# A change to a kernel

A Trainium2 kernel in raw Bass. Each change is traced through the code before it is run; then its result is given, and at the end why.

## The inputs

The reference program's inputs, by name, type and shape:

~~~text
L0_attn_x: float32 [1, 2048, 128]
L0_attn_W_in: float32 [128, 288]
L0_attn_w_conv: float32 [4, 1, 288]
L0_attn_b_conv: float32 [288]
L0_attn_theta: float32 [1, 1, 32, 4, 4]
L0_attn_decay_slopes: float32 [28]
L0_attn_anchor_slopes: float32 [4]
L0_attn_score_scale: float32 [32]
L0_attn_deriv_logits: float32 [3]
L0_attn_norm_scale: float32 [32]
L0_attn_W_re: float32 [16, 4]
L0_attn_W_im: float32 [16, 4]
L0_attn_W_out: float32 [128, 128]
L0_ffn_router_w: float32 [64, 128]
L0_ffn_correction_bias: float32 [64]
L0_ffn_up_w: float32 [64, 128, 64]
L0_ffn_down_w: float32 [64, 64, 128]
L0_ffn_shared_up_w: float32 [128, 256]
L0_ffn_shared_down_w: float32 [256, 128]
L0_c: float32 [1, 128]
L0_wmod: float32 [128, 768]
L1_attn_Wqa: float32 [128, 64]
L1_attn_Wqb: float32 [64, 128]
L1_attn_Wkva: float32 [128, 32]
L1_attn_Wkvb: float32 [32, 64]
L1_attn_Wout: float32 [128, 128]
L1_attn_bout: float32 [128]
L1_ffn_w_router: float32 [128, 8]
L1_ffn_w_gating: float32 [128, 8]
L1_ffn_w_gate: float32 [8, 128, 512]
L1_ffn_w_up: float32 [8, 128, 512]
L1_ffn_w_down: float32 [8, 512, 128]
L1_c: float32 [1, 128]
L1_wmod: float32 [128, 768]
~~~

## The kernel

This version passes the check below. Parts that the changes do not touch are left out, as marked.

~~~python
from contextlib import ExitStack
import concourse.bass as bass
from concourse import mybir
F32 = mybir.dt.float32
BF16 = mybir.dt.bfloat16
F32R = mybir.dt.float32r
ALU = mybir.AluOpType
ACT = mybir.ActivationFunctionType
AX_X = mybir.AxisListType.X
P = 128
T = 2048
D = 128
NT = T // P
CW = 512
NC = T // CW
TPC = CW // P
K0, H0, M0 = 32, 4, 4
TAPS = 4
E0, I0, ISH = 64, 64, 256
NG0, GE0, TOPG, TOPK = 8, 8, 4, 8
GP = 4
NPAIR = E0 // 2
NLOAD = NPAIR // GP
NSH = ISH // P
EH = E0 // 2
NCB = 3 * EH
LOOK = 3
NBUF = LOOK + 1
H1, G1, HD = 16, 4, 8
QL, KVL = 64, 32
HPG = H1 // G1
PRODUCTS = ((0, 0), (0, 1), (1, 0), (1, 1), (0, 2), (2, 0))
NPART = 3
KROWS = len(PRODUCTS) * HD
MROWS = KROWS + 2
STRIP = 64
NITEM = NC * G1
E1, F1 = 8, 512
FT = F1 // P
TURN = 6.283185
HALF_PI = 1.5707963267948966
INV_2PI = 0.15915494309189535
ROUND = 12582912.0
BIG = 1.0e30
EPS = 1e-5
def attention_schedule():
    steps = [(n, j) for n in range(NITEM) for j in range(TPC * (n // G1 + 1))]
    first = {}
    for k, (n, _) in enumerate(steps):
        first.setdefault(n, k)
    scores = []
    for n in range(NITEM):
        c = n // G1
        blocks = [("scores", t, u) for t in range(TPC * c, TPC * c + TPC) for u in range(c)]
        blocks += [("diag", 0, 0), ("below3", 0, 0), ("below12", 0, 0)]
        for k, (what, t, u) in enumerate(blocks):
            scores += [(what, n, t, u, i) for i in range(HPG)]
            if c < NC - 1 and (len(blocks) - 1 - k) < HPG - 1:
                scores.append(("stack", -1, c + 1, n % G1, k + HPG - 1 - len(blocks)))
            if k == 0 and n > 0:
                scores.append(("maxima", n - 1))
    scores.append(("maxima", NITEM - 1))
    end = {n: max(k for k, x in enumerate(scores) if x[1] == n and x[0] != "maxima") + 1 for n in range(NITEM)}
    slots = [scores[:end[1]]]
    done = end[1]
    late = {}
    for n in range(NITEM):
        s = first[n] + TPC * (n // G1 + 1)
        late.setdefault(s + 1, []).append(("out", n))
        if n % G1 == G1 - 1:
            late.setdefault(s + 2, []).append(("turned", n // G1))
            late.setdefault(s + 3, []).append(("product", n // G1))
    for k in range(len(steps)):
        rate = 0
        for n in range(2, NITEM):
            if first[n] - 3 >= k:
                want = min(end[n] + HPG + 1, len(scores)) - done
                rate = max(rate, -(-want // (first[n] - 2 - k)))
        here = scores[done:done + rate]
        done += len(here)
        slots.append(here + late.pop(k, []))
    assert done == len(scores)
    tail = [x for k in sorted(late) for x in late[k]]
    return steps, slots, tail
def adaln_two_layers(nc, A, out):
    ctx = ExitStack()
    with ctx:
        def sb(name, shape, dt=F32):
            return ctx.enter_context(nc.sbuf_tensor(name, shape, dt))
        def sem(name):
            return ctx.enter_context(nc.semaphore(name))
        xt = sb("xt", [P, NT, D])
        xn = sb("xn", [P, NT, D])
        PAD = TAPS - 1
# ... lines 95 to 125 left out
        AW = 40800
        PW0 = 12288
        PW1 = 22528
        with nc.sbuf_tensor("arena_a", [P, PW1], F32) as arena_a:
# ... lines 130 to 132 left out
        ps = ctx.enter_context(nc.psum_tensor("ps", [P, 8, CW], F32))
# ... lines 134 to 180 left out
        scores = take([NT, E0])
# ... lines 182 to 197 left out
        VTAIL = AW - NT * G1 * 32
        ETAIL = VTAIL - G1 * 3 * NPART * P // 2
# ... lines 200 to 214 left out
        mx = take([2, HPG, TPC, 8])
        nmx = take([HPG * TPC])
        nrow = take([2, P], BF16)
# ... lines 218 to 242 left out
        cw_dram = nc.dram_tensor("expert_weights", [E1, T], F32).ap()
# ... lines 244 to 255 left out
        ld_nm = [sem(f"ld_nm{g}") for g in range(G1)]
# ... lines 257 to 338 left out
        stack_mm = sem("stack_mm")
        stack_ready = sem("stack_ready")
        v_mm = sem("v_mm")
        v_ready = sem("v_ready")
        rope_done = sem("rope_done")
        split_ready = sem("split_ready")
        slot_mm = sem("slot_mm")
        slot_read = sem("slot_read")
        nm_ready = sem("nm_ready")
        p2_mm = sem("p2_mm")
# ... lines 349 to 365 left out
        ffn_u = sem("ffn_u")
        ffn_silu = sem("ffn_silu")
        ffn_prod = sem("ffn_prod")
        ffn_hi = sem("ffn_hi")
        ffn_lo = sem("ffn_lo")
        ffn_down = sem("ffn_down")
        y1_ready = sem("y1_ready")
        y1_tr = sem("y1_tr")
        out_ready = sem("out_ready")
        STEPS, SLOTS, LAST_SLOTS = attention_schedule()
        NFIRST = len(SLOTS[0])
        PRE = 3 * G1
        STACKS = [(c, g, kind) for c in range(NC) for g in range(G1) for kind in range(3)]
        def slot_bank(m):
            return m % 2 if m < NFIRST else (0, 1, 7)[m % 3]
        ORDER = [x for part in SLOTS for x in part] + LAST_SLOTS
        READ = {}
        for what in ORDER:
            READ[what] = 1 + sum(1 for x in READ if (x[0] == "stack") == (what[0] == "stack"))
        def slot_before(m):
            same = [k for k in range(m) if slot_bank(k) == slot_bank(m)]
            return ORDER[same[-1]] if same else None
        NITEM0 = min(k for k, x in enumerate(SLOTS[0]) if x[1] == 1 or x[0] == "maxima")
        HALF = GP * NC
        MU = 2 * GP * NC
        assert MU == 2 * FT * NC
        N_IT0 = NLOAD // 2
        N_IT1 = E1 // 2
        def up0(slot, part, pair):
            return wsp0[:, slot, part, pair * P:(pair + 1) * P]
        def down0(slot, part, pair):
            return wsp0[:, slot, part, GP * P + pair * P:GP * P + (pair + 1) * P]
        def w1(slot, part, which, ft):
            return wsp1[:, slot, part, which * F1 + ft * P:which * F1 + (ft + 1) * P]
        def comb_bank(c):
            return 2 - 2 * (c % 2)
        def piece(n):
            return slice(n * CW, (n + 1) * CW)
        def tiles(c):
            return range(TPC * c, TPC * c + TPC)
        def chunk(c):
            return slice(c * CW, (c + 1) * CW)
        col = {n: i for i, n in enumerate(
            "c0 c1 sc0 sc1 bval bgate bs ssb ss slope nabs esl usl dsl msl rsl lsl zsl sp nsd".split())}
        def tc(name, n=1, parts=P):
            return tiny[0:parts, col[name]:col[name] + n]
        theta_c = tiny[:, 20:24]
        theta_n = tiny[:, 24:28]
# ... lines 414 to 424 left out
        def _(sp):
# ... lines 426 to 443 left out
            def by_head(dst, lo, n, src):
                sp.dma_start(dst[H0 * lo:H0 * (lo + n), :],
                             src.rearrange("(k h b) -> k h b", h=1, b=1).broadcast_to([n, H0, 1]))\
                  .then_inc(ld_small, 16)
# ... lines 448 to 469 left out
            def load0(slot, n):
                sp.dma_start(wslot[:, slot, 0:GP * P].rearrange("p (e f) -> p e f", f=I0),
                             up_v[:, bass.ds(2 * GP * n, 2 * GP), :]).then_inc(ld_w0[slot], 16)
                sp.dma_start(wslot[:, slot, GP * P:2 * GP * P].rearrange("p (n d) -> p n d", d=D),
                             down_v[:, bass.ds(GP * n, GP), :]).then_inc(ld_w0[slot], 16)
# ... lines 475 to 498 left out
            def load1(slot, e):
                for which in range(2):
                    sp.dma_start(wslot[:, slot, which * F1:(which + 1) * F1],
                                 w1_views[which][bass.ds(e, 1), :, :].rearrange("a p n -> (a p) n"))\
                      .then_inc(ld_w1[slot], 16)
                sp.dma_start(wslot[:, slot, 2 * F1:3 * F1].rearrange("p (n d) -> p n d", d=D),
                             w1_views[2][bass.ds(e, 1), :, :, :].rearrange("a p n d -> (a p) n d"))\
                  .then_inc(ld_w1[slot], 16)
            sp.wait_ge(moe_down, N_IT0 * MU)
            sp.dma_start(ropec, A["ropec"]).then_inc(ld_rope, 16)
            sp.dma_start(ropes, A["ropes"]).then_inc(ld_rope, 16)
            sp.dma_start(ropek, A["ropek"].rearrange("p (a t) -> p a t", a=2)).then_inc(ld_rope, 16)
            for slot in range(2):
                load1(slot, slot)
            def maxima_rows(n):
                c, g = n // G1, n % G1
                sp.wait_ge(slot_read, READ["maxima", n])
                for s in range(2):
                    sp.dma_start(qst[KROWS + s:P:STRIP, g, c].rearrange("p a t -> p (a t)"),
                                 nrow[s * HPG * TPC:(s + 1) * HPG * TPC, n % 2, :]).then_inc(ld_nm[g], 16)
            for n in range(NITEM):
                maxima_rows(n)
            sp.wait_ge(cwT_ready, 1)
            sp.dma_start(cw_dram, cwT[0:E1, :]).then_inc(st_cw, 16)
            sp.wait_ge(st_cw, 16)
            def load_cwb(slot, e):
                sp.dma_start(cwb[:, slot, :], cw_dram[bass.ds(e, 1), :].broadcast_to([P, T]))\
                  .then_inc(ld_cwb[slot], 16)
            load_cwb(1, 1)
# ... lines 528 to 565 left out
        def _(pe):
            mm = nc.tensor.matmul
            def norm(i, after=lambda c: None):
                for c in range(NC):
                    pe.wait_ge(ln_xn, i * NC + c + 1)
                    if c == 0 and i == 0:
                        pe.wait_ge(ld_const, 32)
                    if c >= 2:
                        pe.wait_ge(ln_h, i * NC + c - 1)
                    for k, t in enumerate(tiles(c)):
                        last = nc.tensor.transpose(ps[:, c % 2, k * P:(k + 1) * P], xn[:, t, :], ident[:, :])
                    last.then_inc(ln_tr, 1)
                    after(c)
# ... lines 579 to 586 left out
            norm(0)
            def project(bank, grp, c, done):
                for k in range(TAPS):
                    last = mm(ps[:, bank, :], wfold[:, k, grp, :], hT[:, c * CW + k:c * CW + k + CW],
                              start=(k == 0), stop=(k == TAPS - 1))
                last.then_inc(done, 1)
            pe.wait_ge(fold_ready, 3)
            pe.wait_ge(pad_zero, 1)
            pe.wait_ge(mod_ready, 1)
            def values0(c):
                if c >= 1:
                    pe.wait_ge(xv_ready, c)
                project(4, 0, c, zv_mm)
            def gates0(c):
                if c >= 1:
                    pe.wait_ge(gate_ready, c)
                project(5, 1, c, zg_mm)
# ... lines 604 to 626 left out
            def out0(c):
                pe.wait_ge(yg_ready, c + 1)
                if c == 0:
                    pe.wait_ge(wo_ready, 1)
                pe.wait_ge(zs_lin, NC)
                if c >= 2:
                    pe.wait_ge(x1_ready, c - 1)
                for k, t in enumerate(tiles(c)):
                    last = mm(ps[:, 2 + c % 2, k * P:(k + 1) * P], yg[:, t * P:(t + 1) * P], wo0[:, :],
                              start=True, stop=True)
                last.then_inc(o0_mm, 1)
# ... lines 638 to 650 left out
            def route0(c):
                pe.wait_ge(ln_h, 1 * NC + c + 1)
                for t in tiles(c):
                    last = mm(ps[:, 4 + t // 8, (t % 8) * E0:(t % 8 + 1) * E0],
                              hT[:, PAD + t * P:PAD + (t + 1) * P], rwT[:, :], start=True, stop=True)
                last.then_inc(lg_mm, 1)
            norm(1, lambda c: route0(c - 1) if c else None)
            route0(NC - 1)
            def rhs(c):
                return hT[:, PAD + c * CW:PAD + (c + 1) * CW]
            pe.wait_ge(ld_sel, 48)
            def shared_up(n):
                if n >= 2:
                    pe.wait_ge(sh_hid, n - 1)
                mm(ps[:, n % 2, :], wsh[:, 0, (n // NC) * P:(n // NC + 1) * P], rhs(n % NC),
                   start=True, stop=True).then_inc(sh_up, 1)
            def shared_down(n):
                pe.wait_ge(sh_hid, n + 1)
                if n == 0:
                    pe.wait_ge(sig_ready, 1)
                mm(ps[:, 4 + n % NC, :], wsh[:, 1, (n // NC) * P:(n // NC + 1) * P], hid[:, n % 2, :],
                   start=(n < NC), stop=False).then_inc(sh_down, 1)
            NSU = NSH * NC
# ... lines 674 to 702 left out
            def three(bank, w, x, start, stop):
                mm(bank, w(0), x(0), start=start, stop=False)
                mm(bank, w(0), x(1), start=False, stop=False)
                return mm(bank, w(1), x(0), start=False, stop=stop)
# ... lines 707 to 719 left out
            def sum0(n0, k, last_one):
                pair, c = k // NC, k % NC
                pe.wait_ge(moe_lo, n0 + (k + 1))
                three(ps[:, 4 + c, :], lambda i: down0((pair // GP) % 2, i, pair % GP),
                      lambda i: hid0[:, k % NBUF, i, :], False, last_one).then_inc(moe_down, 1)
# ... lines 725 to 746 left out
            def queries(c):
                pe.wait_ge(ln_h, 2 * NC + c + 1)
                if c == 0:
                    pe.wait_ge(x2_ready, NC)
                if c >= 2:
                    pe.wait_ge(rope_done, 2 * (c - 1))
                b = 4 - 2 * (c % 2)
                mm(ps[:, b, :], wq[:, 0, :], rhs(c), start=True, stop=True)
                mm(ps[:, b + 1, :], wq[:, 1, :], rhs(c), start=True, stop=True).then_inc(q_mm, 1)
            def keys(c):
                pe.wait_ge(ln_h, 2 * NC + c + 1)
                mm(ps[32 * c:32 * c + 32, 6, :], wkv[:, 0, :], rhs(c), start=True, stop=True,
                   tile_position=(0, 32 * c))
                mm(ps[32 * c:32 * c + 32, 7, :], wkv[:, 1, :], rhs(c), start=True, stop=True,
                   tile_position=(0, 32 * c)).then_inc(k_mm, 1)
            def values_all():
                pe.wait_ge(rope_done, 6)
                for t in range(NT):
                    last = mm(ps[:, 4, t * 32:(t + 1) * 32], hT[:, PAD + t * P:PAD + (t + 1) * P], wkv[:, 2, :],
                              start=True, stop=True)
                last.then_inc(v_mm, 1)
            def after_turn(c):
                if c >= 1:
                    if c <= 2:
                        queries(c - 1)
                    keys(c - 1)
            def stack(e, b):
                c, g, kind = STACKS[e]
                r = slice(0, P) if kind else slice(32 * c, 32 * c + 32)
                for a in range(NPART):
                    last = mm(b, spread[r, g, kind, a, :], (q3[:, c, a, :] if kind else k3[r, a, :]),
                              start=(a == 0), stop=(a == NPART - 1))
                return last
            def stacks_before():
                pe.wait_ge(ld_e, 16)
                pe.wait_ge(ksplit_ready, 1)
                for e in range(PRE):
                    if e == 1:
                        pe.wait_ge(split_ready, 1)
                    if e >= 2:
                        pe.wait_ge(stack_ready, e - 1)
                    stack(e, ps[:, 6 + e % 2, :]).then_inc(stack_mm, 1)
            slot_at = [0]
            def slot(what):
                m = slot_at[0]
                slot_at[0] += 1
                old = slot_before(m)
                if old and old[0] == "stack":
                    pe.wait_ge(stack_ready, PRE + READ[old])
                elif old:
                    pe.wait_ge(slot_read, READ[old])
                b = ps[:, slot_bank(m), :]
                if what[0] == "stack":
                    e = PRE + READ[what] - 1
                    pe.wait_ge(split_ready, STACKS[e][0] + 1)
                    stack(e, b).then_inc(stack_mm, 1)
                    return
                if what[0] in ("scores", "diag", "below3", "below12"):
                    _, n, t, u, i = what
                    c, g = n // G1, n % G1
                    pe.wait_ge(stack_ready, 3 * (n + 1))
                    r = slice(STRIP * (i % 2), STRIP * (i % 2) + KROWS)
                    def pairs(at_, tq, k0, kw, stop=True):
                        return mm(b[:, at_:at_ + kw], qst[r, g, tq // TPC, i // 2, tq % TPC * P:(tq % TPC + 1) * P], kst[r, g, k0:k0 + kw],
                                  start=True, stop=stop, skip_group_check=not stop)
                    if what[0] == "scores":
                        last = pairs(0, t, u * CW, CW)
                    elif what[0] == "below3":
                        last = pairs(0, TPC * c + 3, c * CW, 3 * P)
                    elif what[0] == "below12":
                        pairs(0, TPC * c + 1, c * CW, P)
                        last = pairs(P, TPC * c + 2, c * CW, 2 * P)
                    else:
                        for k in range(TPC):
                            pairs(k * P, TPC * c + k, c * CW + k * P, P, stop=False)
                        last = mm(b, identb[:, :], maskqk[:, :].unsqueeze(1).broadcast_to([P, TPC, P]),
                                  start=False, stop=True, skip_group_check=True)
                elif what[0] == "maxima":
                    pe.wait_ge(nm_ready, what[1] + 1)
                    last = nc.tensor.transpose(b[0:2 * HPG * TPC, 0:P // 2].bitcast(BF16),
                                               nm2.rearrange("p s n -> p (s n)"), identb[:, :])
                elif what[0] == "out":
                    n = what[1]
                    pe.wait_ge(o_copy, n + 1)
                    for k in range(TPC):
                        last = nc.tensor.transpose(b[:, k * P:(k + 1) * P], oT[:, n % 2, k * P:(k + 1) * P],
                                                   ident[:, :])
                elif what[0] == "turned":
                    c = what[1]
                    pe.wait_ge(slot_read, READ["out", c * G1 + G1 - 1])
                    for k, t in enumerate(tiles(c)):
                        last = nc.tensor.transpose(b[:, k * P:(k + 1) * P], otok[:, t, :], ident[:, :])
                else:
                    c = what[1]
                    pe.wait_ge(slot_read, READ["turned", c])
                    for k in range(TPC):
                        last = mm(b[:, k * P:(k + 1) * P], oTT[:, c % 2, k * P:(k + 1) * P], wo1[:, :],
                                  start=True, stop=True)
                last.then_inc(slot_mm, 1)
            def sum_scores(s, pair):
                n, j = STEPS[s]
                c, g = n // G1, n % G1
                off = max(0, j - TPC * c) * P
                if s >= 1:
                    pe.wait_ge(p2_exp, 2 * s + pair - 1)
                full = off + P if j >= TPC * c else off
                def part(i, lo, hi, stop):
                    r = slice(STRIP * i, STRIP * i + MROWS)
                    return mm(ps[:, 2 + 2 * pair + i, lo:hi], kst[r, g, j * P:(j + 1) * P],
                              qst[r, g, c, pair, lo:hi], start=True, stop=stop)
                if full > off:
                    for i in range(2):
                        part(i, off, full, False)
                    for i in range(2):
                        last = mm(ps[:, 2 + 2 * pair + i, off:full], identb[:, :], maskkq[:, :], start=False, stop=True)
                if full < CW:
                    for i in range(2):
                        last = part(i, full, CW, True)
                last.then_inc(p2_mm, 1)
            def values(s):
                n, j = STEPS[s]
                c, g = n // G1, n % G1
                off = max(0, j - TPC * c) * P
                pe.wait_ge(p2_exp, 2 * s + 2)
                if j == 0 and n >= 1:
                    pe.wait_ge(o_copy, n)
                for i in range(HPG):
                    last = mm(ps[32 * i:32 * i + 32, 6, off:CW], vaug[:, j, g, :],
                              probs[:, s % 2, i, off:CW], start=(j == 0), stop=(j == TPC * c + TPC - 1),
                              tile_position=(0, 32 * i))
                last.then_inc(pv_mm, 1)
# ... lines 878 to 880 left out
            stacks_before()
            for what in SLOTS[0][:NITEM0]:
                slot(what)
            queries(3)
            values_all()
            for what in SLOTS[0][NITEM0:]:
                slot(what)
            pe.wait_ge(v_ready, 1)
            pe.wait_ge(rope_done, 2 * NC)
            for s, (n, j) in enumerate(STEPS):
                beside = SLOTS[s + 1]
                if j == 0:
                    pe.wait_ge(ld_nm[n % G1], 32 * (n // G1 + 1))
                cuts = [0, (len(beside) + 3) // 4, (len(beside) + 1) // 2, len(beside)]
                sum_scores(s, 0)
                for what in beside[cuts[0]:cuts[1]]:
# ... lines 897 to 902 left out
                for what in beside[cuts[2]:cuts[3]]:
                    slot(what)
            values(len(STEPS) - 1)
            for what in LAST_SLOTS:
                slot(what)
            def route1(c):
                pe.wait_ge(ln_h, 3 * NC + c + 1)
                for t in tiles(c):
                    last = mm(ps[:, 2, t * 2 * E1:(t + 1) * 2 * E1], hT[:, PAD + t * P:PAD + (t + 1) * P], wr1[:, :],
                              start=True, stop=True)
                last.then_inc(lg1_mm, 1)
# ... lines 914 to 916 left out
            for c in range(NC):
                for k, t in enumerate(tiles(c)):
                    last = mm(ps[:, 4 + c, k * P:(k + 1) * P], cw[:, t, 0:1].broadcast_to([P, P]), ident[:, :],
                              is_transpose=True, start=True, stop=True)
# ... lines 921 to 926 left out
            def look1(k, n0, w_parts, h_parts):
                e, ft, c = k // (FT * NC), k // NC % FT, k % NC
                if k % HALF == 0:
                    pe.wait_ge(w1_lo, w_parts)
                    pe.wait_ge(hc_lo, h_parts)
                if n0 is not None:
                    pe.wait_ge(ffn_prod, n0 + (k - 1))
                three(ps[:, k % 2, :], lambda i: w1(e, i, 0, ft), lambda i: hs1[:, i, chunk(c)],
                      True, True).then_inc(ffn_g, 1)
                three(ps[:, 2 + k % 2, :], lambda i: w1(e, i, 1, ft), lambda i: hcw[:, e, i, chunk(c)],
                      True, True).then_inc(ffn_u, 1)
            def sum1(n0, k, first, last_one):
                e, ft, c = k // (FT * NC), k // NC % FT, k % NC
                pe.wait_ge(ffn_lo, n0 + (k + 1))
                three(ps[:, 4 + c, :], lambda i: w1(e, i, 2, ft), lambda i: hid1[:, k % NBUF, i, :],
                      first, last_one).then_inc(ffn_down, 1)
            pe.wait_ge(hs_lo[1], NC)
            for k in range(LOOK):
# ... lines 945 to 971 left out
        def _(act):
            a = nc.scalar.activation
            own = [0]
            def step(ins):
                own[0] += 1
                ins.then_inc(s_a, 1)
            def settle():
                act.wait_ge(s_a, own[0])
# ... lines 980 to 999 left out
            def values(c):
                act.wait_ge(zv_mm, c + 1)
                if c >= 2:
                    act.wait_ge(xv_used, c - 1)
                a(xv[:, c % 2, :], ps[:, 4, :], ACT.Identity, bias=tc("bval")).then_inc(xv_ready, 1)
            def gates(c):
                act.wait_ge(zg_mm, c + 1)
                a(gate[:, chunk(c)], ps[:, 5, :], ACT.Silu, bias=tc("bgate")).then_inc(gate_ready, 1)
            def trig(c):
                act.wait_ge(phi_ready, c + 1)
                step(a(ang[:, c % 2], phi[:, c % 2], ACT.Abs))
                settle()
                step(a(ang[:, c % 2], ang[:, c % 2], ACT.Sin, bias=nsc, scale=-TURN))
                step(a(phi[:, c % 2], phi[:, c % 2], ACT.Sin, scale=-TURN))
                settle()
                nc.scalar.activation(nsc_copy, nsc, ACT.Copy).then_inc(trig_ready, 1)
            def squares(c):
                if c >= 1:
                    act.wait_ge(ss_mm, c)
                for i in range(2):
                    act.wait_ge(num_ready, 2 * M0 * c + M0 * (i + 1))
                    a(sqs[:, M0 * i:M0 * i + M0], nums[:, c % 2, M0 * i:M0 * i + M0], ACT.Square)\
                        .then_inc(sq_ready, 1)
            def root(c):
                act.wait_ge(q_ready, c + 1)
                a(ssq, ssq, ACT.Sqrt).then_inc(rt_ready, 1)
# ... lines 1026 to 1058 left out
            def high0(slot, n, loaded):
                if loaded is not None:
                    act.wait_ge(ld_w0[slot], loaded)
                a(wsp0[:, slot, 0, piece(n)], wslot[:, slot, piece(n)], ACT.Copy).then_inc(w0_hi, 1)
            high0(0, 0, 32)
            high0(0, 1, None)
            act.wait_ge(lg_mm, NC)
            a(scores.rearrange("p (b n) e -> p b (n e)", b=2), ps[:, 4:6, :], ACT.Sigmoid).then_inc(sig_ready, 1)
            for n in range(NSH * NC):
                act.wait_ge(sh_up, n + 1)
# ... lines 1069 to 1083 left out
            def relu0(n0, k):
                act.wait_ge(moe_up, n0 + (k + 1))
                a(relu[:, k % NBUF, :], ps[:, k % 2, :], ACT.Relu).then_inc(moe_relu, 1)
            def sq_unit(n0, k):
                act.wait_ge(moe_relu, n0 + (k + 1))
                a(sq0[:, k % NBUF, :], relu[:, k % NBUF, :], ACT.Square).then_inc(moe_sq, 1)
            def high_unit(n0, k):
                act.wait_ge(moe_prod, n0 + (k + 1))
                a(hid0[:, k % NBUF, 0, :], prod0[:, k % NBUF, :], ACT.Copy).then_inc(moe_hi, 1)
            def units0(n0, nb, loads, last_iteration):
                for k in range(MU):
                    two, one = ((n0, k + i) if k + i < MU else (nb, k + i - MU) for i in (2, 1))
                    if one[0] is not None:
                        sq_unit(*one)
                    if k % 4 != 3:
                        high_unit(n0, k)
                    if two[0] is not None:
                        relu0(*two)
                    half, u = k // HALF, k % HALF
                    if u in (4, 6) and not (last_iteration and half):
                        high0((half + 1) % 2, u // 2 - 2, loads * 16 + (32 if half == 0 else 64))
            relu0(0, 0)
# ... lines 1106 to 1114 left out
            def stack_copy(e, bank):
                act.wait_ge(stack_mm, e + 1)
                c, g, kind = STACKS[e]
                if kind:
                    a(qst[:, g, c, kind - 1, :], ps[:, bank, :], ACT.Copy).then_inc(stack_ready, 1)
                else:
                    a(kst[:, g, chunk(c)], ps[:, bank, :], ACT.Identity, bias=onerow[:, :]).then_inc(stack_ready, 1)
            slot_at = [0]
            def slots(some):
                for what in some:
                    if what[0] == "stack":
                        stack_copy(PRE + READ[what] - 1, slot_bank(slot_at[0]))
                    slot_at[0] += 1
            norm(2)
            for e in range(PRE):
                stack_copy(e, 6 + e % 2)
            slots(SLOTS[0][:NITEM0])
            act.wait_ge(v_mm, 1)
            act.wait_ge(vzero, 2)
            a(vaug[:, :, :, 0:HD], ps[:, 4, :].rearrange("p (n g d) -> p n g d", g=G1, d=HD), ACT.Copy)\
                .then_inc(v_ready, 1)
            slots(SLOTS[0][NITEM0:])
            def copy_out(n, steps):
                act.wait_ge(pv_mm, steps)
                if n >= 2:
                    act.wait_ge(slot_read, READ["out", n - 2])
                a(oT[:, n % 2, :], ps[:, 6, :], ACT.Copy).then_inc(o_copy, 1)
            scale = float(HD) ** -0.5
            for s, (n, j) in enumerate(STEPS):
                off = max(0, j - TPC * (n // G1)) * P
                beside = SLOTS[s + 1]
                cut = (len(beside) + 3) // 4
                for pair in range(2):
                    act.wait_ge(p2_mm, 2 * s + pair + 1)
                    if s >= 2:
                        act.wait_ge(pv_mm, s - 1)
                    a(probs[:, s % 2, 2 * pair:2 * pair + 2, off:CW],
                      ps[:, 2 + 2 * pair:4 + 2 * pair, off:CW], ACT.Exp, scale=scale).then_inc(p2_exp, 1)
                    slots(beside[cut:] if pair else beside[:cut])
                if s >= 1 and STEPS[s - 1][0] != n:
                    copy_out(n - 1, s)
            copy_out(NITEM - 1, len(STEPS))
            norm(3)
            def high1(slot, n, loaded):
                if loaded is not None:
                    act.wait_ge(ld_w1[slot], loaded)
                a(wsp1[:, slot, 0, piece(n)], wslot[:, slot, piece(n)], ACT.Copy).then_inc(w1_hi, 1)
# ... lines 1162 to 1165 left out
            def high_stream(slot, c, n):
                act.wait_ge(hc_prod, n + 1)
                a(hcw[:, slot, 0, chunk(c)], hcf[:, c, :], ACT.Copy).then_inc(hc_hi, 1)
            def silu1(n0, k):
                act.wait_ge(ffn_g, n0 + (k + 1))
                a(silg[:, k % 2, :], ps[:, k % 2, :], ACT.Silu).then_inc(ffn_silu, 1)
            def high_hid(n0, k):
                act.wait_ge(ffn_prod, n0 + (k + 1))
                a(hid1[:, k % NBUF, 0, :], prod1[:, k % NBUF, :], ACT.Copy).then_inc(ffn_hi, 1)
            def units1(n0, nb, it2, last_iteration):
                for k in range(MU):
                    n = (n0, k + 1) if k + 1 < MU else (nb, 0)
                    if n[0] is not None:
                        silu1(*n)
                    high_hid(n0, k)
                    half, u = k // HALF, k % HALF
                    if last_iteration and half:
                        continue
                    if u in (4, 6, 8):
# ... lines 1185 to 1201 left out
        def _(dve):
            v = nc.vector
            own = [0]
            def step(ins):
                own[0] += 1
                ins.then_inc(s_v, 1)
            def settle():
                dve.wait_ge(s_v, own[0])
            def chain(ins):
                step(ins)
                settle()
# ... lines 1213 to 1255 left out
            def x_loaded(c):
                dve.wait_ge(ld_x[c], 16)
# ... lines 1258 to 1274 left out
            def front(c):
                b = c % 2
                dve.wait_ge(xv_ready, c + 1)
                for m in range(M0):
                    step(v.tensor_scalar(phi[:, b, m, :], xv[:, b, :], theta_n[:, m:m + 1], None, ALU.mult))
                settle()
                chain(v.tensor_scalar(ang[:, b], phi[:, b], ROUND, -ROUND, ALU.add, ALU.add))
                v.tensor_tensor(phi[:, b], ang[:, b], phi[:, b], ALU.subtract).then_inc(phi_ready, 1)
# ... lines 1283 to 1309 left out
            def mean_square(c):
                chain(v.tensor_scalar(tmp[:, 1, :], den[:, chunk(c)], 1e-4, None, ALU.max))
                chain(v.scalar_tensor_tensor(tmp[:, 1, :], tmp[:, 1, :], EPS, tmp[:, 1, :], ALU.mult, ALU.mult))
                dve.wait_ge(ss_mm, c + 1)
                v.scalar_tensor_tensor(ssq, ps[:, c % 2, :], 1.0 / (2 * H0 * M0), tmp[:, 1, :], ALU.mult, ALU.add)\
                    .then_inc(q_ready, 1)
            def gated(c):
                dve.wait_ge(rt_ready, c + 1)
                chain(v.reciprocal(fac[:, 0, :], ssq))
                dve.wait_ge(gate_ready, c + 1)
                chain(v.tensor_tensor(fac[:, 1, :], fac[:, 0, :], gate[:, chunk(c)], ALU.mult))
                dve.wait_ge(y_mm, c + 1)
                v.tensor_tensor(yg[:, chunk(c)], ps[:, 6 + c % 2, :], fac[:, 1, :], ALU.mult).then_inc(yg_ready, 1)
            def residual(c, bank, mm_done, done):
                dve.wait_ge(mm_done, c + 1)
                v.tensor_tensor(xt[:, TPC * c:TPC * c + TPC, :].rearrange("p n d -> p (n d)"),
                                ps[:, bank, :],
                                xt[:, TPC * c:TPC * c + TPC, :].rearrange("p n d -> p (n d)"), ALU.add)\
                    .then_inc(done, 1)
            ones_b = ones_w[:, :].broadcast_to([P, CW])
            chain(v.memset(ones_w[:, :], 1.0))
# ... lines 1331 to 1342 left out
            v.tensor_scalar(tc("nsd"), tc("sp"), -1.0, None, ALU.mult).then_inc(slope_ready, 1)
            v.tensor_reduce(dmax, dlog, AX_X, ALU.max, negate=True).then_inc(dl_max, 1)
            dve.wait_ge(dl_exp, 1)
            chain(v.reciprocal(dsum, dsum))
# ... lines 1347 to 1357 left out
            for c in range(NC):
                dve.wait_ge(zs_mm, c + 1)
                chain(v.tensor_scalar(pw[:, chunk(c)], ps[:, 2 + c % 2, :], tc("ss"), tc("ssb"), ALU.mult, ALU.add))
                v.tensor_scalar(pw[:, chunk(c)], pw[:, chunk(c)], 20.0, -20.0, ALU.min, ALU.max).then_inc(zs_lin, 1)
            dve.wait_ge(tw_ready, 1)
            for c in range(NC):
# ... lines 1364 to 1380 left out
            def added0(c):
                if c >= NC - 2:
                    residual(c, 2 + c % 2, o0_mm, x1_ready)
                dve.wait_ge(x1_ready, c + 1)
            norm(1, added0)
            def low_h(l):
                for c in range(NC):
                    dve.wait_ge(ln_h, (2 * l + 1) * NC + c + 1)
                    hs = (hs0, hs1)[l]
                    v.tensor_tensor(hs[:, 1, chunk(c)], hT[:, PAD + c * CW:PAD + (c + 1) * CW],
                                    hs[:, 0, chunk(c)].bitcast(F32), ALU.subtract).then_inc(hs_lo[l], 1)
            def low0(slot, n, count):
                dve.wait_ge(w0_hi, count)
                v.tensor_tensor(wsp0[:, slot, 1, piece(n)], wslot[:, slot, piece(n)],
                                wsp0[:, slot, 0, piece(n)].bitcast(F32), ALU.subtract).then_inc(w0_lo, 1)
# ... lines 1396 to 1400 left out
            NGT = NT * NG0
# ... lines 1402 to 1405 left out
            def per_group(x):
                return x.unsqueeze(2).broadcast_to([P, NGT, GE0])
            def quarter(x, k, n):
                return x.rearrange("p n e -> p (n e)")[:, k * 2 * NGT:k * 2 * NGT + n * NGT]\
                    .rearrange("p (g e) -> p g e", e=n)
# ... lines 1411 to 1449 left out
            def by_load(x, q):
                return x.rearrange("p n (i q x) -> p q n i x", q=2, x=2 * GP)[:, q]
            def part(q, m):
                return comb3[:, q, :, m, :].rearrange("p n (i x) -> p n i x", x=2 * GP)
# ... lines 1454 to 1468 left out
            def prod_unit(n0, k):
                dve.wait_ge(moe_sq, n0 + (k + 1))
                dve.wait_ge(moe_cb, n0 + (k + 1))
                v.tensor_tensor(prod0[:, k % NBUF, :], ps[:, 2 + k % 2, :], sq0[:, k % NBUF, :], ALU.mult)\
                    .then_inc(moe_prod, 1)
            def low_unit(n0, h0, k):
                if k % 4 == 3:
                    dve.wait_ge(moe_prod, n0 + (k + 1))
                    v.tensor_copy(hid0[:, k % NBUF, 0, :], prod0[:, k % NBUF, :]).then_inc(moe_hi_own, 1)
                    dve.wait_ge(moe_hi_own, h0 + (k // 4 + 1))
                else:
                    dve.wait_ge(moe_hi, h0 * 3 + (k + 1 - (k + 1) // 4))
                v.tensor_tensor(hid0[:, k % NBUF, 1, :], prod0[:, k % NBUF, :],
                                hid0[:, k % NBUF, 0, :].bitcast(F32), ALU.subtract).then_inc(moe_lo, 1)
            def units0(n0, nb, h0, loads, last_iteration):
                for k in range(MU):
                    n = (n0, k + 1) if k + 1 < MU else (nb, 0)
                    if n[0] is not None:
                        prod_unit(*n)
                    low_unit(n0, h0, k)
                    half, u = k // HALF, k % HALF
                    if u in (5, 7) and not (last_iteration and half):
                        m = (u - 5) // 2
                        low0((half + 1) % 2, m, loads * 2 + (2 * half + 3 + m))
# ... lines 1493 to 1500 left out
            def added1(c):
                residual(c, 2 + c % 2, y0_tr, x2_ready)
                dve.wait_ge(x2_ready, c + 1)
            norm(2, added1)
            chain(v.memset(mx, -BIG))
            dve.wait_ge(ld_rope, 48)
            def rope_q(c):
                b, bank = c % 2, 4 - 2 * (c % 2)
                dve.wait_ge(q_mm, c + 1)
                if c == 1:
                    dve.wait_ge(ksplit_ready, 1)
                elif c >= 2:
                    dve.wait_ge(split_ready, c - 1)
                v.tensor_tensor(ra[:, b, :], ps[:, bank, :], ropec[:, chunk(c)], ALU.mult).then_inc(rope_done, 1)
                v.tensor_tensor(rb[:, b, :], ps[:, bank + 1, :], ropes[:, chunk(c)], ALU.mult).then_inc(rope_done, 1)
                dve.wait_ge(rope_done, 2 * c + 2)
                chain(v.tensor_tensor(ra[:, b, :], ra[:, b, :], rb[:, b, :], ALU.add))
                split(q3[:, c], ra[:, b, :]).then_inc(split_ready, 1)
            def split(parts3, x):
                chain(v.tensor_copy(parts3[:, 0, :], x))
                chain(v.tensor_tensor(x, x, parts3[:, 0, :], ALU.subtract))
                chain(v.tensor_copy(parts3[:, 1, :], x))
                return v.tensor_tensor(parts3[:, 2, :], x, parts3[:, 1, :], ALU.subtract)
            def rope_k():
                dve.wait_ge(k_mm, NC)
                v.tensor_tensor(ra[:, 1, :], ps[:, 6, :], ropek[:, 0, :], ALU.mult).then_inc(krope_done, 1)
                v.tensor_tensor(rb[:, 1, :], ps[:, 7, :], ropek[:, 1, :], ALU.mult).then_inc(krope_done, 1)
                dve.wait_ge(krope_done, 2)
                chain(v.tensor_tensor(ra[:, 1, :], ra[:, 1, :], rb[:, 1, :], ALU.add))
                split(k3, ra[:, 1, :]).then_inc(ksplit_ready, 1)
            slot_at = [0]
            def slot(what):
                m = slot_at[0]
                slot_at[0] += 1
                if what[0] == "stack":
                    return
                dve.wait_ge(slot_mm, READ[what])
                b = ps[:, slot_bank(m), :]
                if what[0] in ("scores", "diag", "below3", "below12"):
                    _, n, t, u, i = what
                    m8 = mx[:, n % 2, 2 * (i % 2) + i // 2]
                    if what[0] == "scores":
                        v.tensor_reduce(m8[:, t % TPC, 4 + u:5 + u], b, AX_X, ALU.max).then_inc(slot_read, 1)
                    elif what[0] == "diag":
                        v.tensor_reduce(m8[:, :, 3], b.rearrange("p (t k) -> p t k", k=P), AX_X, ALU.max)\
                            .then_inc(slot_read, 1)
                    elif what[0] == "below3":
                        v.tensor_reduce(m8[:, 3, 0:1], b[:, 0:3 * P], AX_X, ALU.max).then_inc(slot_read, 1)
                    else:
                        v.tensor_reduce(m8.rearrange("p t m -> p (t m)")[:, 15:18],
                                        b[:, 0:3 * P].rearrange("p (t k) -> p t k", k=P), AX_X, ALU.max)\
                            .then_inc(slot_read, 1)
                        if i == HPG - 1:
                            maxima(n, READ[what])
                elif what[0] == "maxima":
                    n = what[1]
                    if n >= 2:
                        dve.wait_ge(ld_nm[(n - 2) % G1], 32 * ((n - 2) // G1 + 1))
                    v.tensor_copy(nrow[0:2 * HPG * TPC, n % 2, :], b[0:2 * HPG * TPC, 0:P // 2].bitcast(BF16))\
                        .then_inc(slot_read, 1)
                elif what[0] == "out":
                    n = what[1]
                    c, g = n // G1, n % G1
                    o = b.rearrange("p (n h w) -> p n h w", h=HPG, w=32)
                    chain(v.reciprocal(rden[:, n % 2], o[:, :, :, HD]))
                    for k in range(TPC):
                        last = v.tensor_tensor(otok[:, TPC * c + k, g * HPG * HD:(g + 1) * HPG * HD]
                                               .rearrange("p (h d) -> p h d", d=HD),
                                               o[:, k, :, 0:HD],
                                               rden[:, n % 2, k, :].unsqueeze(2).broadcast_to([P, HPG, HD]), ALU.mult)
                        if k < TPC - 1:
                            step(last)
                    last.then_inc(slot_read, 1)
                elif what[0] == "turned":
                    v.tensor_copy(oTT[:, what[1] % 2, :], b).then_inc(slot_read, 1)
                else:
                    c = what[1]
                    x = xt[:, TPC * c:TPC * c + TPC, :].rearrange("p n d -> p (n d)")
                    dve.wait_ge(bias_ready, 1)
                    v.tensor_tensor(x, b, x, ALU.add).then_inc(slot_read, 1)
                    dve.wait_ge(slot_read, READ[what])
                    for t in tiles(c):
                        step(v.bn_stats(stats[:, t, :], xt[:, t, :]))
            def maxima(n, count):
                dve.wait_ge(slot_read, count)
                chain(v.tensor_reduce(nmx, mx[:, n % 2].rearrange("p h t u -> p (h t) u"), AX_X,
                                      ALU.max, negate=True))
                chain(v.tensor_copy(nm2[:, 0, :], nmx))
                v.tensor_tensor(nm2[:, 1, :], nmx, nm2[:, 0, :], ALU.subtract).then_inc(nm_ready, 1)
            rope_q(0)
            rope_k()
            rope_q(1)
            for what in SLOTS[0][:NITEM0]:
                slot(what)
            rope_q(2)
            for what in SLOTS[0][NITEM0:]:
                slot(what)
            rope_q(3)
            for s in range(len(STEPS)):
                for what in SLOTS[s + 1]:
                    slot(what)
            for what in LAST_SLOTS:
                slot(what)
            norm(3, None, counted=True)
            low_h(1)
            def low1(slot, n, count):
                dve.wait_ge(w1_hi, count)
                v.tensor_tensor(wsp1[:, slot, 1, piece(n)], wslot[:, slot, piece(n)],
                                wsp1[:, slot, 0, piece(n)].bitcast(F32), ALU.subtract).then_inc(w1_lo, 1)
# ... lines 1610 to 1628 left out
            def prod_stream(slot, c, loaded):
                dve.wait_ge(ld_cwb[slot], loaded)
                v.tensor_tensor(hcf[:, c, :], hT[:, PAD + c * CW:PAD + (c + 1) * CW], cwb[:, slot, chunk(c)],
                                ALU.mult).then_inc(hc_prod, 1)
            def low_stream(slot, c, n):
                dve.wait_ge(hc_hi, n + 1)
                v.tensor_tensor(hcw[:, slot, 1, chunk(c)], hcf[:, c, :],
                                hcw[:, slot, 0, chunk(c)].bitcast(F32), ALU.subtract).then_inc(hc_lo, 1)
            def prod_hid(n0, k):
                dve.wait_ge(ffn_silu, n0 + (k + 1))
                dve.wait_ge(ffn_u, n0 + (k + 1))
                v.tensor_tensor(prod1[:, k % NBUF, :], ps[:, 2 + k % 2, :], silg[:, k % 2, :], ALU.mult)\
                    .then_inc(ffn_prod, 1)
            def low_hid(n0, k):
                dve.wait_ge(ffn_hi, n0 + (k + 1))
                v.tensor_tensor(hid1[:, k % NBUF, 1, :], prod1[:, k % NBUF, :],
                                hid1[:, k % NBUF, 0, :].bitcast(F32), ALU.subtract).then_inc(ffn_lo, 1)
# ... lines 1646 to 1678 left out
_INS = ['L0_attn_x', 'L0_attn_W_in', 'L0_attn_w_conv', 'L0_attn_b_conv', 'L0_attn_theta', 'L0_attn_decay_slopes',
# ... lines 1680 to 1687 left out
    def bf16_bits(x):
        return (x.astype(f32).view(np.uint32) >> 16).astype(np.uint16)
# ... lines 1690 to 1727 left out
def kernel(**inputs):
# ... lines 1729 to 1735 left out
    for name, a in every.items():
        arrays[f"in_{name}"] = a
        aps[name] = nc.dram_tensor(f"in_{name}", a.shape, mybir.dt.from_np(a.dtype), kind="ExternalInput").ap()
        if a.dtype == np.uint16:
            aps[name] = aps[name].bitcast(BF16)
    out = nc.dram_tensor("out_0", (1, T, D), F32, kind="ExternalOutput").ap()
# ... lines 1742 to 1745 left out
~~~

## The check

Each version is built for the chip and then run in the instruction-level simulator with its race detector on. The run must end, and the outputs must be finite and agree with the reference within bounds. A version can fail by a data race, a semaphore race, a deadlock, NaN or inf, wrong values, a read of memory that it has not written, or a refusal by the build. The simulator fills memory that was never written with NaN and refuses most reads of bytes that still belong to an earlier tile.

## Change 1, to the kernel above

~~~diff
--- before.py
+++ after.py
@@ -34,7 +34,10 @@
 KROWS = len(PRODUCTS) * HD
 MROWS = KROWS + 2
 STRIP = 64
-NITEM = NC * G1
+ITEMS = ((0, 0), (1, 0), (2, 0), (3, 0), (3, 1), (3, 2), (3, 3), (2, 1), (2, 2), (2, 3), (1, 1), (1, 2), (1, 3),
+         (0, 1), (0, 2), (0, 3))
+NITEM = len(ITEMS)
+LAST_OF = {c: n for n, (c, g) in enumerate(ITEMS)}
 E1, F1 = 8, 512
 FT = F1 // P
 TURN = 6.283185
@@ -44,35 +47,40 @@
 BIG = 1.0e30
 EPS = 1e-5
 def attention_schedule():
-    steps = [(n, j) for n in range(NITEM) for j in range(TPC * (n // G1 + 1))]
+    steps = [(n, j) for n, (c, _) in enumerate(ITEMS) for j in range(TPC * (c + 1))]
     first = {}
     for k, (n, _) in enumerate(steps):
         first.setdefault(n, k)
+    stacks, needed = [], []
+    for c, g in ITEMS:
+        for x in [(a, g, 0) for a in range(c + 1)] + [(c, g, 1), (c, g, 2)]:
+            if x not in stacks:
+                stacks.append(x)
+        needed.append(len(stacks))
     scores = []
-    for n in range(NITEM):
-        c = n // G1
+    for n, (c, _) in enumerate(ITEMS):
         blocks = [("scores", t, u) for t in range(TPC * c, TPC * c + TPC) for u in range(c)]
         blocks += [("diag", 0, 0), ("below3", 0, 0), ("below12", 0, 0)]
+        ahead = stacks[needed[n]:needed[n + 1]] if n + 1 < NITEM else []
         for k, (what, t, u) in enumerate(blocks):
             scores += [(what, n, t, u, i) for i in range(HPG)]
-            if c < NC - 1 and (len(blocks) - 1 - k) < HPG - 1:
-                scores.append(("stack", -1, c + 1, n % G1, k + HPG - 1 - len(blocks)))
             if k == 0 and n > 0:
                 scores.append(("maxima", n - 1))
+            scores += [("stack", -1) + x for x in ahead[k * len(ahead) // len(blocks):(k + 1) * len(ahead) // len(blocks)]]
     scores.append(("maxima", NITEM - 1))
     end = {n: max(k for k, x in enumerate(scores) if x[1] == n and x[0] != "maxima") + 1 for n in range(NITEM)}
-    slots = [scores[:end[1]]]
-    done = end[1]
+    done = end[0] + HPG + 1
+    slots = [scores[:done]]
     late = {}
-    for n in range(NITEM):
-        s = first[n] + TPC * (n // G1 + 1)
+    for n, (c, _) in enumerate(ITEMS):
+        s = first[n] + TPC * (c + 1)
         late.setdefault(s + 1, []).append(("out", n))
-        if n % G1 == G1 - 1:
-            late.setdefault(s + 2, []).append(("turned", n // G1))
-            late.setdefault(s + 3, []).append(("product", n // G1))
+        if n == LAST_OF[c]:
+            late.setdefault(s + 2, []).append(("turned", c))
+            late.setdefault(s + 3, []).append(("product", c))
     for k in range(len(steps)):
         rate = 0
-        for n in range(2, NITEM):
+        for n in range(1, NITEM):
             if first[n] - 3 >= k:
                 want = min(end[n] + HPG + 1, len(scores)) - done
                 rate = max(rate, -(-want // (first[n] - 2 - k)))
@@ -81,7 +89,7 @@
         slots.append(here + late.pop(k, []))
     assert done == len(scores)
     tail = [x for k in sorted(late) for x in late[k]]
-    return steps, slots, tail
+    return steps, slots, tail, stacks, needed
 def adaln_two_layers(nc, A, out):
     ctx = ExitStack()
     with ctx:
@@ -372,10 +380,9 @@
         y1_ready = sem("y1_ready")
         y1_tr = sem("y1_tr")
         out_ready = sem("out_ready")
-        STEPS, SLOTS, LAST_SLOTS = attention_schedule()
+        STEPS, SLOTS, LAST_SLOTS, STACKS, NEEDED = attention_schedule()
         NFIRST = len(SLOTS[0])
-        PRE = 3 * G1
-        STACKS = [(c, g, kind) for c in range(NC) for g in range(G1) for kind in range(3)]
+        PRE = NEEDED[0]
         def slot_bank(m):
             return m % 2 if m < NFIRST else (0, 1, 7)[m % 3]
         ORDER = [x for part in SLOTS for x in part] + LAST_SLOTS
@@ -385,6 +392,7 @@
         def slot_before(m):
             same = [k for k in range(m) if slot_bank(k) == slot_bank(m)]
             return ORDER[same[-1]] if same else None
+        assert [x[2:] for x in ORDER if x[0] == "stack"] == STACKS[PRE:]
         NITEM0 = min(k for k, x in enumerate(SLOTS[0]) if x[1] == 1 or x[0] == "maxima")
         HALF = GP * NC
         MU = 2 * GP * NC
@@ -511,11 +519,11 @@
             for slot in range(2):
                 load1(slot, slot)
             def maxima_rows(n):
-                c, g = n // G1, n % G1
+                c, g = ITEMS[n]
                 sp.wait_ge(slot_read, READ["maxima", n])
                 for s in range(2):
                     sp.dma_start(qst[KROWS + s:P:STRIP, g, c].rearrange("p a t -> p (a t)"),
-                                 nrow[s * HPG * TPC:(s + 1) * HPG * TPC, n % 2, :]).then_inc(ld_nm[g], 16)
+                                 nrow[s * HPG * TPC:(s + 1) * HPG * TPC, n % 2, :]).then_inc(ld_nm[n % G1], 16)
             for n in range(NITEM):
                 maxima_rows(n)
             sp.wait_ge(cwT_ready, 1)
@@ -803,8 +811,8 @@
                     return
                 if what[0] in ("scores", "diag", "below3", "below12"):
                     _, n, t, u, i = what
-                    c, g = n // G1, n % G1
-                    pe.wait_ge(stack_ready, 3 * (n + 1))
+                    c, g = ITEMS[n]
+                    pe.wait_ge(stack_ready, NEEDED[n])
                     r = slice(STRIP * (i % 2), STRIP * (i % 2) + KROWS)
                     def pairs(at_, tq, k0, kw, stop=True):
                         return mm(b[:, at_:at_ + kw], qst[r, g, tq // TPC, i // 2, tq % TPC * P:(tq % TPC + 1) * P], kst[r, g, k0:k0 + kw],
@@ -833,7 +841,7 @@
                                                    ident[:, :])
                 elif what[0] == "turned":
                     c = what[1]
-                    pe.wait_ge(slot_read, READ["out", c * G1 + G1 - 1])
+                    pe.wait_ge(slot_read, READ["out", LAST_OF[c]])
                     for k, t in enumerate(tiles(c)):
                         last = nc.tensor.transpose(b[:, k * P:(k + 1) * P], otok[:, t, :], ident[:, :])
                 else:
@@ -845,7 +853,7 @@
                 last.then_inc(slot_mm, 1)
             def sum_scores(s, pair):
                 n, j = STEPS[s]
-                c, g = n // G1, n % G1
+                c, g = ITEMS[n]
                 off = max(0, j - TPC * c) * P
                 if s >= 1:
                     pe.wait_ge(p2_exp, 2 * s + pair - 1)
@@ -865,7 +873,7 @@
                 last.then_inc(p2_mm, 1)
             def values(s):
                 n, j = STEPS[s]
-                c, g = n // G1, n % G1
+                c, g = ITEMS[n]
                 off = max(0, j - TPC * c) * P
                 pe.wait_ge(p2_exp, 2 * s + 2)
                 if j == 0 and n >= 1:
@@ -1141,7 +1149,7 @@
                 a(oT[:, n % 2, :], ps[:, 6, :], ACT.Copy).then_inc(o_copy, 1)
             scale = float(HD) ** -0.5
             for s, (n, j) in enumerate(STEPS):
-                off = max(0, j - TPC * (n // G1)) * P
+                off = max(0, j - TPC * ITEMS[n][0]) * P
                 beside = SLOTS[s + 1]
                 cut = (len(beside) + 3) // 4
                 for pair in range(2):
@@ -1538,6 +1546,10 @@
                 b = ps[:, slot_bank(m), :]
                 if what[0] in ("scores", "diag", "below3", "below12"):
                     _, n, t, u, i = what
+                    c = ITEMS[n][0]
+                    if n >= 2 and c < ITEMS[n - 2][0] and (what[0] == "scores" and (t, u) == (TPC * c, 0)
+                                                           or what[0] == "diag" and c == 0) and i == 0:
+                        chain(v.memset(mx[:, n % 2, :, :, 4 + c:7], -BIG))
                     m8 = mx[:, n % 2, 2 * (i % 2) + i // 2]
                     if what[0] == "scores":
                         v.tensor_reduce(m8[:, t % TPC, 4 + u:5 + u], b, AX_X, ALU.max).then_inc(slot_read, 1)
@@ -1560,7 +1572,7 @@
                         .then_inc(slot_read, 1)
                 elif what[0] == "out":
                     n = what[1]
-                    c, g = n // G1, n % G1
+                    c, g = ITEMS[n]
                     o = b.rearrange("p (n h w) -> p n h w", h=HPG, w=32)
                     chain(v.reciprocal(rden[:, n % 2], o[:, :, :, HD]))
                     for k in range(TPC):
~~~

### Trace

1. The hunks, in order.
- `ITEMS`, `NITEM = len(ITEMS)` (16), `LAST_OF`: a new item order.
- `attention_schedule`: builds `stacks` and `needed`, places the next item's stacks in the current item's blocks, sets `done = end[0] + HPG + 1`, starts the rate loop at n = 1, and keys `late` on `LAST_OF`.
- The return value gains `stacks, needed`.
- `PRE = NEEDED[0]`; `STACKS` comes from the schedule. This touches `stacks_before` (banks 6, 7), `stack_mm`, `stack_ready`.
- A new assert on the stack order.
- `maxima_rows`: destination `qst[.., g, c]` from `ITEMS`, semaphore `ld_nm[n % G1]`.
- PE `slot`: waits `stack_ready >= NEEDED[n]`.
- `turned` waits on `READ["out", LAST_OF[c]]`.
- `sum_scores`, `values` and the ScalarE `off` take c, g from `ITEMS`.
- A VectorE memset of `mx[:, n % 2, :, :, 4 + c:7]`.
- VectorE `out` takes c, g from `ITEMS`.
Lines 878 to 880, 897 to 902, `norm` and `take` are left out and are not relied on.

2. Stacks. Item 0, (0,0), adds (0,0,0), (0,0,1), (0,0,2): needed 3. Items 1 to 3 add three each: 6, 9, 12. Item 4, (3,1), adds four key stacks and two query stacks: 18, then 24 and 30. Items 7 to 15 add two each, ending at 48. So `PRE` = 3, and 45 stacks go into slots.

3. The list `scores` by hand. For n = 0 there are three blocks and `ahead = stacks[3:6]`; the slice `k * 3 // 3:(k + 1) * 3 // 3` gives one stack per block.
- 0 to 3: diag. 4: stack (1,0,0).
- 5 to 8: below3. 9: stack (1,0,1).
- 10 to 13: below12. 14: stack (1,0,2).
- 15 to 18: ("scores", 1, 4, 0, i) for i = 0..3.
- 19: ("maxima", 0), appended at `k == 0 and n > 0`.
A stack carries `x[1] = -1`, so `end[0]` = 13 + 1 = 14 and `done` = 14 + 4 + 1 = 19. `SLOTS[0] = scores[:19]` holds indices 0 to 18. The constant `HPG + 1` covers four scores and the maxima entry but not the stack at index 14, so the cut falls one short of index 19. In the earlier version the cut was `end[1]`, which lies past index 19.

4. Do the asserts hold? The list has 576 score entries, 45 stacks and 16 maxima: 637. There are 160 steps and `first[15]` = 156. `end[15]` = 636, so `want` aims at 637. At k = 153 the divisor is 156 − 2 − 153 = 1 and the rest is taken, so `done == len(scores)` holds. The `ahead` slices are consecutive pieces of `stacks[3:]` and `ORDER` keeps the list order, which satisfies the new assert. `NITEM0` = 15, the first index with `x[1] == 1`. The schedule builds.

5. Does anything stall or race before the step loop? `stacks_before` waits `ksplit_ready >= 1`, then writes banks 6, 7, 6. For e = 2 it waits `stack_ready >= 1`, the ScalarE copy out of bank 6.
- Slot 4 (bank 0) waits `slot_read >= 3` for slot 2 and `split_ready >= 2`. VectorE issues `rope_q(1)` before its first slot.
- Slot 6, also bank 0, waits `stack_ready >= PRE + 1` = 4, which is the copy of slot 4.
- Slots 15 to 18 wait `stack_ready >= NEEDED[1]` = 6. ScalarE reaches 6 with slot 14, inside `SLOTS[0][:15]`.
- `values_all` waits `rope_done >= 6`, met by `rope_q(2)` after VectorE's slot 13. `rope_done >= 8` is met by `rope_q(3)` after slot 18.
Item 0 reads `kst` columns 0:512 while ScalarE writes columns 512:1024, and these are disjoint. TensorE arrives at the step loop with `slot_mm` = 16, and `slot_read` rises to 16.

6. Where does ("maxima", 0) land? At k = 0, `first[1]` = 4. Item 1 has 28 scores, one maxima entry and two stacks before its last block ends, so `end[1]` = 15 + 31 = 46. Then `want` = 51 − 19 = 32 and the rate is 16; item 2 asks only 80 / 10 = 8. `SLOTS[1] = scores[19:35]`, and its first entry is ("maxima", 0). `READ["maxima", 0]` = 12 + 4 + 1 = 17.

7. Can the first wait of the step loop be met? At s = 0, n = 0, j = 0, TensorE executes `pe.wait_ge(ld_nm[n % G1], 32 * (n // G1 + 1))`, that is `ld_nm[0] >= 32`. This comes before `sum_scores(s, 0)` and before `beside[cuts[0]:cuts[1]]`.
- The printed increments of `ld_nm[0]` are the two DMAs of `maxima_rows(0)`, and they are issued after `sp.wait_ge(slot_read, READ["maxima", n])`, a value of 17.
- The 17th `slot_read` increment is VectorE's `tensor_copy` into `nrow`, behind `dve.wait_ge(slot_mm, READ[what])`, also 17.
- The 17th `slot_mm` increment is TensorE's transpose of `nm2` in `slot(("maxima", 0))`. It is the first entry of `SLOTS[1]` and stands in TensorE's stream after the wait on `ld_nm[0]`.
TensorE waits on the sync queue, which waits on VectorE, which waits on TensorE. `slot_mm` and `slot_read` stay at 16 and `ld_nm[0]` stays at 0. ScalarE stops at `act.wait_ge(p2_mm, 1)`. No timing breaks the cycle. The Trainium skill, in "Debugging Trainium Hangs", lists an unsatisfiable set of semaphore waits as a usual cause of a kernel hang.

8. Do later items share the shortfall? For item 1 a stack stands at 46, scores at 47 to 50, and ("maxima", 1) at 51. After k = 1, `done` = 51. At k = 2, item 2 (`end[2]` = 94, `first[2]` = 12) asks (99 − 51) / 8 = 6 entries, so index 51 goes into `SLOTS[3]`, ahead of step 4. The margin `first[n] - 3` absorbs the extra stack there. Item 0 has no such margin.

9. The semaphore index. `ld_nm[n % G1]` gains 32 per item, matching the TensorE wait and the VectorE wait `32 * ((n - 2) // G1 + 1)` on `ld_nm[(n - 2) % G1]`. Item n + 4 issues its DMAs only after its own maxima slot, which TensorE runs long after passing the wait for item n, so the counts are unambiguous.

10. The memset. It fires for n = 7, 8 (columns 6:7), n = 10, 11 (5:7) and n = 13, 14 (4:7). It is an fp32 SBUF write on VectorE, which is legal. Its predecessor on those bytes is the chained reduce in `maxima(n - 2)`, itself behind `dve.wait_ge(slot_read, count)`, and `chain` settles the memset before the next reduce. Column 7, written by below12 through `[:, 15:18]`, is left alone.

11. `turned`. `LAST_OF` = {3: 6, 2: 9, 1: 12, 0: 15}. Each is the last `out` of its chunk, and `oTT[:, c % 2]` alternates 1, 0, 1, 0. These slots lie beyond the stall and agree with their waits.

12. Weighing. The asserts hold, and the work before the step loop is ordered by printed waits. One fault is certain on every schedule: ("maxima", 0) is placed behind the `ld_nm[0] >= 32` wait that depends on it. The hunks of steps 9 to 11 are never reached and show no fault. The run is expected to stop at step 0 of the attention loop in a deadlock among TensorE, the sync queue and VectorE.

Verdict before the run: it deadlocks (chance of passing: 2 in 100).

### Result

The version deadlocked.

~~~text
DeadlockException: Deadlock detected!
simulate(): machine quiescent with 36 timeline(s) still parked — deadlock:
  core 0 I-10971: parked on SemWait { wait: SyncWait { sync_type: semaphore, id: 210, ant_name: Some("slot_mm"), wait_mode: sem_ge_imm, wait_value: Some(17), wait_reg: None }, receive_overhead_ns: 7 }
  core 0 I-13017: parked on SemWait { wait: SyncWait { sync_type: semaphore, id: 96, ant_name: Some("barrier_Pool_Activation_PE_DVE_SP_gather"), wait_mode: sem_ge_imm, wait_value: Some(4), wait_reg: None }, receive_overhead_ns: 8 }
  core 0 I-157: parked on SemWait { wait: SyncWait { sync_type: semaphore, id: 211, ant_name: Some("slot_read"), wait_mode: sem_ge_imm, wait_value: Some(17), wait_reg: None }, receive_overhead_ns: 0 }
[cut]
~~~

## Trying a fix

Step 7 found this: the parked `slot_mm` 17 is VectorE's wait, `slot_read` 17 the sync queue's; TensorE's `ld_nm` line is not visible, the message being cut. `done = end[0] + HPG + 1` needs the real position of ("maxima", 0); the rate loop's `want` carries the same slip.

~~~diff
--- before.py
+++ after.py
@@ -69,6 +69,6 @@
             scores += [("stack", -1) + x for x in ahead[k * len(ahead) // len(blocks):(k + 1) * len(ahead) // len(blocks)]]
     scores.append(("maxima", NITEM - 1))
-    end = {n: max(k for k, x in enumerate(scores) if x[1] == n and x[0] != "maxima") + 1 for n in range(NITEM)}
-    done = end[0] + HPG + 1
+    ready = {n: scores.index(("maxima", n)) + 1 for n in range(NITEM)}
+    done = ready[0]
     slots = [scores[:done]]
     late = {}
@@ -83,5 +83,5 @@
         for n in range(1, NITEM):
             if first[n] - 3 >= k:
-                want = min(end[n] + HPG + 1, len(scores)) - done
+                want = ready[n] - done
                 rate = max(rate, -(-want // (first[n] - 2 - k)))
         here = scores[done:done + rate]
~~~

`SLOTS[0]` now holds 20 entries, ending with ("maxima", 0), so its transpose precedes the `ld_nm[0]` wait. `ready[1]` is 52, giving 16 entries in each of the first two steps; `ready[15]` is 637, so the assert holds. Bank 7 is first reused at slot 20, after its stack copy was awaited. The main risk is in left-out lines, such as `norm(3, None, counted=True)`, which may assume that chunk 3 is finished last. Chance of passing: 77 in 100.

The patched version passed the check.

The run bears out the cause: with ("maxima", 0) in `SLOTS[0]`, the step loop passes and the outputs agree. This cures the fault and keeps the new item order. It issues one more slot before the step loop. The `want` line was not tested alone, and by step 8 item 1 was in time without it. The forecast's risk in `norm(3, None, counted=True)` was a guess at left-out lines. The patched version was not run on a chip.

## Why change 1 failed

The rule comes from the code: at `j == 0` TensorE waits for the rows of item n, so `("maxima", n)` has to be issued before that item's first step. The kernel before the change had the same wait, but its cut `end[1]` = 30 included `("maxima", 0)` at index 20.

A chip would hang too (not run): the cycle holds on every schedule.

The trace in hindsight. Steps 3 and 7 decided it: the cut at 19 and `("maxima", 0)` at index 19, behind the wait.

A false statement, in step 7: "The printed increments of `ld_nm[0]` are the two DMAs of `maxima_rows(0)`". Items 0, 4, 8 and 12 all increment it, eight DMAs. The other six follow on the same queue, so the cycle stands.

Step 1 says the lines left out are not relied on, but step 5 does rely on them: `ksplit_ready`, `split_ready` and `rope_done` need `k_mm` and `q_mm`, and no call of `after_turn`, `keys(3)` or `queries(2)` is printed. Step 5 also passed over `ld_e` and `vzero`, whose increments are left out; waits parked at 17 fit a run that reached the step loop. The lines of steps 9 to 11 stand unchanged in the patched version, which clears them in the simulator only.

To carry over. When a change to a schedule builder cuts a list of work by a fixed offset such as `HPG + 1`, list the entries around the cut by index. Check that each entry which feeds a semaphore wait is still issued ahead of that wait on its engine, the first item above all, since it had no margin here.
